# A change to a kernel

A Trainium2 kernel in raw Bass. Each change is traced through the code before it is run; then its result is given, and at the end why.

## The inputs

From the reference program:

~~~python
kernel_name = 'mk_recurrent_d1_jaxref_r8_23be85'
~~~

The reference program's inputs, by name, type and shape:

~~~text
L0_attn_hidden_states: float32 [2, 1024, 512]
L0_attn_w_qkv: float32 [1536, 512]
L0_attn_q_ln_w: float32 [512]
L0_attn_q_ln_b: float32 [512]
L0_attn_k_ln_w: float32 [512]
L0_attn_k_ln_b: float32 [512]
L0_attn_w_out: float32 [512, 512]
L0_ffn_lora_A: float32 [8, 16, 512]
L0_ffn_lora_B: float32 [8, 512, 16]
L0_ffn_W: float32 [512, 512]
L0_ffn_bias: float32 [512]
L0_ffn_lora_weights: float32 [8]
~~~

## The kernel

This version passes the check below. Parts that the changes do not touch are left out, as marked.

~~~python
from contextlib import ExitStack
import concourse.bass as bass
from concourse import mybir
F32 = mybir.dt.float32
F32R = mybir.dt.float32r
BF16 = mybir.dt.bfloat16
ALU = mybir.AluOpType
ACT = mybir.ActivationFunctionType
AX = mybir.AxisListType
P = 128
B, S, D = 2, 1024, 512
H = 32
HD = D // H
DC = D // P
TILES = B * S // P
GT = 4
GROUPS = TILES // GT
# ... lines 18 to 20 left out
NR, LR = 8, 16
LORA_SCALE = 32 / LR
QH = 4
QUADS = B * H // QH
BUFS = 3
PARTS = 3
# ... lines 27 to 30 left out
K_MAX = R_MAX
K_EXP = R_MAX + PARTS
CW = 512
# ... lines 34 to 49 left out
PIECES = max_pieces()
NP = len(PIECES)
NP0 = sum(p[0] < 4 for p in PIECES)
# ... lines 53 to 74 left out
assert SLOTS[3 * U_M0 + 1] >= NP0
def build(nc, x_in, w_qkv, q_w, q_b, k_w, k_b, w_out, lora_a, lora_b, ffn_w, ffn_bias, lora_w, alibi, out):
    with ExitStack() as ctx:
        sem = lambda name: ctx.enter_context(nc.semaphore(name))
        sb = lambda name, shape, dt: ctx.enter_context(nc.sbuf_tensor(name, shape, dt))
        scratch = {(t, part): nc.dram_tensor(f"{t}{part + 1}_scratch", [B, D, S], BF16, kind="Internal").ap()
                   for t in "qk" for part in range(PARTS)}
        bank = [ctx.enter_context(nc.psum_tensor(f"bank{i}", [P, 512], F32)) for i in range(4)]
        score_t = ctx.enter_context(nc.psum_tensor("score_t", [P, 4, 512], F32))
        v_all = sb("v_all", [P, QUADS, SB, QH * HD], F32)
        z_all = sb("z_all", [P, TILES, D], F32)
        ident = sb("ident", [P, P], F32)
        ident_b = sb("ident_b", [P, P], BF16)
        mask_b = sb("mask_b", [P, P], BF16)
        qT0 = sb("qT0", [P, QH, S], BF16)
        kT0 = sb("kT0", [P, QH, S], BF16)
        ones = sb("ones", [PARTS, S], BF16)
        turner = Turner(nc, sem, sb, [bank[2], bank[3]], ident, scratch)
        quad_in = QuadLoads(sem, scratch, alibi, ones)
        project_stage(nc, sem, bank, score_t, turner, quad_in, v_all, z_all, ident, ident_b, mask_b, qT0, kT0, ones,
# ... lines 95 to 98 left out
        attend_stage(nc, sem, bank, score_t, turner, quad_in, qT0, kT0, v_all, ident, ident_b, mask_b, attn, w_out, wo_hi, wo_lo)
        combine_stage(nc, sem, bank, x_in, wo_hi, wo_lo, z_all, attn, ident, out)
class Turner:
    UP = 4
    FULL0, P3_0, STORE0 = 4, 2, 48
    def __init__(self, nc, sem, sb, qk_bank, ident, scratch):
        self.nc, self.qk_bank, self.ident, self.scratch = nc, qk_bank, ident, scratch
        self.qk = [sb(f"qk{i}", [P, 2, 2, D], F32) for i in range(2)]
# ... lines 107 to 112 left out
        self.qk_full = sem("qk_full")
# ... lines 114 to 118 left out
    def tensor(self, pe, n, par, k, pair):
        pe.wait_ge(self.qk_norm, (n >> 2) * 2 + 2)
        pe.wait_ge(self.qk_full, 2 * n - 2 + self.FULL0)
        for x in range(2):
            c = 2 * (k % 2) + x
            for t in range(2):
                mm = pe.transpose(self.qk_bank[par][:, (2 * x + t) * P:(2 * x + t + 1) * P],
                                  self.qk[pair][:, k // 2, t, c * P:(c + 1) * P], self.ident[:, :])
        mm.then_inc(self.qk_turned, 1)
    def scalar(self, act, n, par, k, pair):
# ... lines 129 to 132 left out
        for x in range(2):
            c = 2 * (k % 2) + x
            act.activation(self.full[par][:, x, :], self.qk_bank[par][:, x * 2 * P:(x + 1) * 2 * P], ACT.Identity,
                           bias=self.ln[:, 2 * i + 1, c:c + 1], scale=self.ln[:, 2 * i, c:c + 1]).then_inc(self.qk_full, 1)
        act.wait_ge(self.qk_full, 2 * n + 2 + self.FULL0)
        act.activation(self.part[0][par][:, :, :], self.full[par][:, :, :], ACT.Copy).then_inc(self.qk_p1, 1)
    def gpsimd(self, pool, n, par, k, pair):
        pool.wait_ge(self.qk_p1, n + 1)
        pool.tensor_tensor(self.rest[par][:, :, :], self.full[par][:, :, :], self.part[0][par][:, :, :],
                           ALU.subtract).then_inc(self.qk_rest, 1)
        pool.wait_ge(self.qk_p2, n + 1)
        pool.tensor_tensor(self.part[2][par][:, :, :], self.rest[par][:, :, :], self.part[1][par][:, :, :],
                           ALU.subtract).then_inc(self.qk_p3, 1)
# ... lines 146 to 148 left out
    def sync(self, sp, n, par, k, pair):
        t, c0 = "qk"[k // 2], 2 * (k % 2)
        row, tok = (n >> 4) % B, (n >> 2) % 4
        for x, (ready, start) in enumerate(((self.qk_p1, 0), (self.qk_p2, 0), (self.qk_p3, self.P3_0))):
            sp.wait_ge(ready, n + 1 + start)
            dst = self.scratch[t, x][bass.ds(row, 1), c0 * P:(c0 + 2) * P, bass.ds(tok * 2 * P, 2 * P)]
            sp.dma_start(dst.rearrange("a (c p) t -> p (a c) t", p=P), self.part[x][par][:, :, :])\
              .then_inc(self.qk_store[par], 16)
    def last_pair(self, k):
        return (TILES // 2 - 1) * self.UP + k, k % 2, k, 1
    def stored(self, sp, tiles):
        for par in range(2):
            sp.wait_ge(self.qk_store[par], tiles * 48 + self.STORE0)
class QuadLoads:
    SEM = 16 * 2 * (len(TERMS) + 1)
    def __init__(self, sem, scratch, alibi, ones):
        self.scratch, self.alibi, self.ones = scratch, alibi.bitcast(BF16), ones
        self.loaded = [sem(f"qk_loaded{i}") for i in range(BUFS)]
        self.ones_in = sem("ones_in")
        self.ones_set = sem("ones_set")
    def load(self, sp, n, s, q, k):
        for tile, t in ((k, 1), (q, 0)):
            sp.dma_start(tile[0:N_ALIBI, :, :], self.alibi[t].rearrange("(m h) r s -> m r h s", h=QH)[bass.ds(n % (H // QH), 1)]
                         .rearrange("a r h s -> (a r) h s")).then_inc(self.loaded[s], 16)
            for j, term in enumerate(TERMS):
                src = self.scratch["qk"[t], term[t]].rearrange("b (m h d) s -> (b m) d h s", h=QH, d=HD)
                r0 = R_DOT + HD * j
                sp.dma_start(tile[r0:r0 + HD, :, :], src[bass.ds(n, 1)].rearrange("a d h s -> (a d) h s"))\
                  .then_inc(self.loaded[s], 16)
    def load_ones(self, sp, k):
        sp.dma_start(k[R_MAX:K_EXP, :, :], self.ones[:, :].unsqueeze(1).broadcast_to([PARTS, QH, S])).then_inc(self.ones_in, 16)
def project_stage(nc, sem, bank, score_t, turner, quad_in, v_all, z_all, ident, ident_b, mask_b, qT0, kT0, ones,
                  x_in, w_qkv, q_w, q_b, k_w, k_b, lora_a, lora_b, ffn_w, ffn_bias, lora_w):
    WG = 4
    with ExitStack() as ctx:
        sb = lambda name, shape, dt: ctx.enter_context(nc.sbuf_tensor(name, shape, dt))
        wt_hi = sb("wt_hi", [P, DC, WG * D], F32R)
        wt_lo = sb("wt_lo", [P, DC, WG * D], F32R)
        w_raw = [qT0[:, :, :].bitcast(F32), kT0[:, :, :].bitcast(F32)]
        w_raw += [turner.qk[i][:, :, :, :].rearrange("p a b d -> p (a b) d") for i in range(2)]
        xt = sb("xt", [P, GT, D], F32)
        xT_hi = [sb(f"xT_hi{i}", [P, DC, P], F32R) for i in range(2)]
        xT_lo = [sb(f"xT_lo{i}", [P, DC, P], F32R) for i in range(2)]
        ln_rows = sb("ln_rows", [4 * DC, P], F32)
        qk, qk_norm = turner.qk, turner.qk_norm
        bias_bc = sb("bias_bc", [P, D], F32)
        la = sb("la", [P, D], F32)
        lb = sb("lb", [P, DC, NR * LR], F32)
        lbt = sb("lbt", [P, D], F32)
        lwb = sb("lwb", [P, NR], F32)
        eps = sb("eps", [P, 1], F32)
        st = sb("st", [P, 3, 6], F32)
        mv = sb("mv", [P, 3, 2], F32)
        sd = sb("sd", [P, 3], F32)
        rs = sb("rs", [P, 3], F32)
        consts = sem("consts")
        x_in_sem = [sem(f"x_loaded{i}") for i in range(GT)]
        w_in_sem = [sem(f"w_loaded{i}") for i in range(WG)]
        lora_in = sem("lora_loaded")
        small_in = sem("small_loaded")
        lb_scaled = sem("lora_b_scaled")
        ln_turned = sem("ln_turned")
        ln_scaled = sem("ln_scaled")
        lb_turned = sem("lora_b_turned")
        lbt_ready = sem("lora_bt_ready")
        w_turned = sem("w_turned")
        w_hi_done = sem("w_hi_done")
        w_lo_done = sem("w_lo_done")
# ... lines 217 to 222 left out
        q_out = sem("q_out")
# ... lines 224 to 226 left out
        qk_clip = sem("qk_clip")
# ... lines 228 to 233 left out
        turn_bank = [bank[0], bank[1]]
        out_bank = [score_t[:, i, :] for i in range(4)]
        def prep_bank(n):
            ring = out_bank + [bank[2], bank[3]]
            return ring[n % 6] if n < 3 * DC else bank[2 + n % 2]
        xr = x_in.rearrange("b (t p) d -> (b t) p d", p=P)
        w_src = [w_qkv[g * D:(g + 1) * D, :] for g in range(3)] + [ffn_w]
        UP = turner.UP
        LORA, SMALL = 16 * (1 + DC + 1), 16 * 5
        vt = v_all[:, :, :, :].rearrange("p (b m) k f -> p b m k f", b=B)
        def groups(eng, body):
            body(0, True, False)
            with eng.Fori(1, GROUPS - 1) as g:
                body(g, False, False)
            body(GROUPS - 1, False, True)
        def units(g, t, first, unit):
            if not (first and t < 2):
                for x in range(2):
                    k = 2 * (t % 2) + x
                    unit((g * 2 + t // 2 - 1) * UP + k, k % 2, k, 1 - t // 2)
        with nc.Block() as block:
            @block.sync
            def _(sp):
                def load_w(g):
                    sp.dma_start(w_raw[g], w_src[g].rearrange("(t p) d -> p t d", p=P)).then_inc(w_in_sem[g], 16)
                def load_x(t):
                    sp.dma_start(xt[:, t, :], xr[t]).then_inc(x_in_sem[t], 16)
# ... lines 261 to 274 stand in the diff
                load_x(2)
                load_x(3)
                def body(g, first, last):
                    for t in range(GT):
                        if not last:
                            sp.wait_ge(x_turned, g * GT + t + 1)
                            sp.dma_start(xt[:, t, :], xr[bass.ds(g * GT + GT + t, 1)].rearrange("a p d -> (a p) d")).then_inc(x_in_sem[t], 16)
                        units(g, t, first, lambda *unit: turner.sync(sp, *unit))
                        if last and t == 1:
                            turner.stored(sp, SB)
                            sp.wait_ge(w_turned, 2 * DC)
                            quad_in.load(sp, 0, 0, qT0, kT0)
                            sp.wait_ge(quad_in.ones_set, 1)
                            quad_in.load_ones(sp, kT0)
                groups(sp, body)
            @block.gpsimd
            def _(pool):
                pool.memset(eps[:, :], LN_EPS).then_inc(consts, 1)
                for m, v in ((ident, 0.0), (ident_b, 0.0), (mask_b, 0.0)):
                    pool.memset(m[:, :], v).then_inc(consts, 1)
                pool.wait_ge(consts, 4)
                for m in (ident, ident_b):
                    pool.affine_select(out=m[:, :], in_=m[:, :], compare_op=ALU.not_equal, fill=1.0, base=0,
                                       pattern=[[-1, P]], channel_multiplier=1).then_inc(consts, 1)
                pool.affine_select(out=mask_b[:, :], in_=mask_b[:, :], compare_op=ALU.is_ge, fill=MASKED, base=0,
                                   pattern=[[-1, P]], channel_multiplier=1).then_inc(consts, 1)
                pool.memset(ones[:, :], 1.0).then_inc(quad_in.ones_set, 1)
                pool.sem_inc(turner.qk_p3, turner.P3_0)
                for i in range(2):
                    pool.sem_inc(turner.qk_store[i], turner.STORE0)
                def body(g, first, last):
                    for t in range(GT):
                        units(g, t, first, lambda *unit: turner.gpsimd(pool, *unit))
                groups(pool, body)
            @block.scalar
            def _(act):
                act.sem_inc(turner.qk_full, turner.FULL0)
                def weights_hi(g):
                    for n in range(g * DC, (g + 1) * DC):
                        act.wait_ge(w_turned, n + 1)
                        act.activation(wt_hi[:, n % DC, g * D:(g + 1) * D], prep_bank(n)[:, :], ACT.Copy).then_inc(w_hi_done, 1)
                def x_deviation(n):
                    act.wait_ge(x_stat, n + 1)
                    act.activation(sd[:, 2:3], mv[:, 2, 1:2], ACT.Sqrt, bias=eps[:, 0:1]).then_inc(x_sd, 1)
                def x_split(n, par):
                    act.wait_ge(x_turned, n + 1)
                    act.activation(xT_hi[par][:, :, :], turn_bank[par][:, :].rearrange("p (c t) -> p c t", c=DC),
                                   ACT.Copy).then_inc(x_hi, 1)
                act.wait_ge(consts, 1)
                act.activation(sd[:, 0:1], eps[:, 0:1], ACT.Sqrt)
# ... lines 325 to 331 stand in the diff
                        n = g * GT + t
                        nxt = not (last and t == GT - 1)
# ... lines 334 to 339 stand in the diff
                        act.wait_ge(qk_stat, n + 1)
                        act.activation(sd[:, 0:2], mv[:, 0:2, 1], ACT.Sqrt, bias=eps[:, 0:1]).then_inc(qk_sd, 1)
                        if nxt:
                            x_split(n + 1, (t + 1) % 2)
                groups(act, body)
            @block.tensor
            def _(pe):
                pe.wait_ge(consts, 7)
                def turn_weights(n):
                    g, dc = n // DC, n % DC
# ... lines 350 to 356 stand in the diff
                            mm = pe.transpose(dst[:, t * P:(t + 1) * P], w_raw[g][:, t, dc * P:(dc + 1) * P], ident[:, :])
                    else:
                        pe.wait_ge(lbt_ready, 1)
                        pe.matmul(dst[:, :], la[:, dc * P:(dc + 1) * P], lbt[:, :], start=True, stop=False)
                        for t in range(4):
                            mm = pe.matmul(dst[:, t * P:(t + 1) * P], w_raw[g][:, t, dc * P:(dc + 1) * P], ident[:, :],
                                           start=False, stop=(t == 3))
                    mm.then_inc(w_turned, 1)
                def turn_x(n, t):
                    pe.wait_ge(x_norm, n + 1)
                    for c in range(DC):
                        mm = pe.transpose(turn_bank[t % 2][:, c * P:(c + 1) * P], xt[:, t, c * P:(c + 1) * P], ident[:, :])
                    mm.then_inc(x_turned, 1)
                def project(n, t, which, signal):
                    wcols = slice(which * D, (which + 1) * D)
                    terms = [(xT_hi, wt_hi), (xT_hi, wt_lo), (xT_lo, wt_hi)]
                    for j, (a, w) in enumerate(terms):
                        for c in range(DC):
# ... lines 375 to 390 stand in the diff
                        todo = []
                        units(g, t, first, lambda *args: todo.append(args))
                        pe.wait_ge(x_hi, n + 1)
                        pe.wait_ge(x_lo, n + 1)
# ... lines 395 to 415 stand in the diff
                        if first and t == 0:
                            pe.wait_ge(w_lo_done, WG * DC)
                            pe.wait_ge(ln_scaled, 1)
                        project(n, t, 3, z_out)
                groups(pe, body)
            @block.vector
            def _(v):
                v.sem_inc(qk_clip, 2)
                v.sem_inc(v_done, 1)
                v.sem_inc(z_done, 1)
                CHAIN = 5
                chained = [0]
                def chain(ins, base):
                    chained[0] += 1
                    ins.then_inc(dve, 1)
                    v.wait_ge(dve, base + chained[0])
                def stats(slot, src, base):
                    chain(v.bn_stats(st[:, slot, :], src), base)
                    v.sem_inc(waited, 1)
                    return v.bn_aggr(mv[:, slot, :], st[:, slot, :])
                def x_stats(t, k, base):
                    v.wait_ge(x_in_sem[t], 16 * k)
                    stats(2, xt[:, t, :], base).then_inc(x_stat, 1)
                def x_normalise(n, t, base):
                    v.wait_ge(x_sd, n + 1)
                    chain(v.reciprocal(rs[:, 2:3], sd[:, 2:3]), base)
                    v.tensor_scalar(xt[:, t, :], xt[:, t, :], mv[:, 2, 0:1], rs[:, 2:3], ALU.subtract, ALU.mult).then_inc(x_norm, 1)
                def x_split(n, par):
                    v.wait_ge(x_hi, n + 1)
                    v.tensor_tensor(xT_lo[par][:, :, :], turn_bank[par][:, :].rearrange("p (c t) -> p c t", c=DC),
                                    xT_hi[par][:, :, :].bitcast(F32), ALU.subtract).then_inc(x_lo, 1)
                def weights_lo(g, which=range(DC)):
                    for n in (g * DC + dc for dc in which):
# ... lines 449 to 467 stand in the diff
                        ins = v.tensor_scalar(turner.ln[:, 2 * i:2 * i + 2, :],
                                              out_bank[3][:, 2 * i * DC:2 * (i + 1) * DC].rearrange("p (a c) -> p a c", c=DC),
                                              scale, None, ALU.mult)
                    ins.then_inc(ln_scaled, 1)
                    v.wait_ge(small_in, SMALL)
                before = chained[0]
                def body(g, first, last):
                    for t in range(GT):
                        n = g * GT + t
                        nxt = not (last and t == GT - 1)
                        base = n * CHAIN + before
                        todo = []
                        units(g, t, first, lambda *args: todo.append(args))
                        pair = qk[t // 2]
                        chained[0] = 0
                        if nxt:
                            x_stats((t + 1) % GT, g + 1 + (t + 1) // GT, base)
                        for i, ready in ((0, q_out), (1, k_out)):
                            v.wait_ge(ready, n + 1)
                            v.tensor_scalar(pair[:, i, t % 2, :], out_bank[i], -CLIP, CLIP, ALU.max, ALU.min).then_inc(qk_clip, 1)
                            v.wait_ge(qk_clip, 2 * n + i + 3)
                            agg = stats(i, pair[:, i, t % 2, :], base)
                            if i:
                                agg.then_inc(qk_stat, 1)
# ... lines 492 to 500 stand in the diff
                        half = g >> 1
# ... lines 502 to 507 stand in the diff
                        chain(v.reciprocal(rs[:, 0:2], sd[:, 0:2]), base)
                        for i in range(2):
                            ins = v.tensor_scalar(pair[:, i, t % 2, :], pair[:, i, t % 2, :], mv[:, i, 0:1], rs[:, i:i + 1],
                                                  ALU.subtract, ALU.mult)
                        ins.then_inc(qk_norm, 1)
                        v.wait_ge(z_out, n + 1)
                        v.tensor_tensor(z_all[:, bass.ds(n, 1), :].rearrange("p a d -> p (a d)"), out_bank[3], bias_bc[:, :],
                                        ALU.add).then_inc(z_done, 1)
                groups(v, body)
def attend_stage(nc, sem, bank, score_t, turner, quad_in, qT0, kT0, v_all, ident, ident_b, mask_b, attn, w_out, wo_hi, wo_lo):
    with ExitStack() as ctx:
        sb = lambda name, shape, dt: ctx.enter_context(nc.sbuf_tensor(name, shape, dt))
        qT = [qT0] + [sb(f"qT{i}", [P, QH, S], BF16) for i in range(1, BUFS)]
        kT = [kT0] + [sb(f"kT{i}", [P, QH, S], BF16) for i in range(1, BUFS)]
        vq = [sb(f"vq{i}", [P, SB, QH, 32], F32) for i in range(BUFS)]
        prob = [sb(f"prob{i}", [P, QH, CW], F32) for i in range(3)]
        oT = [sb(f"oT{i}", [P, CW], F32) for i in range(2)]
        top = sb("top", [P, 2, SB, QH], F32)
        mrest = sb("mrest", [P, 4, QH], F32)
        msplit = [sb(f"msplit{i}", [P, 4, QH, PARTS], BF16) for i in range(2)]
        mrow = [sb(f"mrow{i}", [QH * PARTS, CW], BF16) for i in range(2)]
        inv = sb("inv", [P, 4, QH], F32)
        warm = sb("warm", [P, 1], F32)
        wo_raw = turner.qk[0][:, :, :, :].rearrange("p a b d -> p (a b) d")
        score_q = [bank[0], bank[1]]
        score_ring = score_q + [score_t[:, i, :] for i in range(4)]
        out_t = bank[2]
        turn = bank[3]
        turn_b = turn[:, :].bitcast(BF16)
        loaded, LOADS = quad_in.loaded, quad_in.SEM
        quad_free = sem("quad_free")
        v_copied = sem("v_copied")
        piece_out = sem("piece_out")
        piece_max = sem("piece_max")
        top_done = sem("top_done")
        m_split = [sem(f"m_split{c}") for c in range(2)]
        m_chain = sem("m_chain")
        v_filled = sem("v_filled")
        turned = sem("turned")
        turn_free = sem("turn_free")
        m_rows = [sem(f"m_rows{c}") for c in range(2)]
        m_in = [sem(f"m_in{c}") for c in range(2)]
        st_out = sem("st_out")
        exp_done = sem("exp_done")
        pv_done = sem("pv_done")
        o_taken = sem("o_taken")
        inv_done = sem("inv_done")
        wo_in = sem("wo_loaded")
        wo_turned = sem("wo_turned")
# ... lines 557 to 564 stand in the diff
            with eng.Fori(0, QUADS // BUFS - 1) as i:
                for s in range(BUFS):
                    step(i * BUFS + s, s, i, BUFS)
            for n in range(QUADS - QUADS % BUFS - BUFS, QUADS):
                step(n, n % BUFS, n // BUFS, QUADS - 1 - n)
        with nc.Block() as block:
            @block.sync
            def _(sp):
                def send_rows(s, c):
# ... lines 574 to 588 stand in the diff
                    if left >= 2:
                        sp.wait_ge(quad_free, n + FREE0)
                        nxt = (s + 2) % BUFS
                        quad_in.load(sp, n + 2, nxt, qT[nxt], kT[nxt])
                    if left >= 1:
                        sp.wait_ge(m_rows[0], n + 2)
                        send_rows((s + 1) % BUFS, 0)
                quads(sp, step)
                sp.wait_ge(m_in[0], 64 * QUADS)
                sp.wait_ge(m_in[1], 64 * QUADS + ROWS0)
# ... lines 599 to 604 stand in the diff
                def copy_v(n, s):
# ... lines 606 to 612 stand in the diff
                        pool.wait_ge(quad_free, n - 1 + FREE0)
                        copy_v(n + 1, (s + 1) % BUFS)
                quads(pool, step)
            @block.scalar
            def _(act):
                act.sem_inc(exp_done, EXP0)
                def maxima_rows(c, wait_rows, use):
                    act.wait_ge(turned, use)
                    if wait_rows is not None:
# ... lines 622 to 629 stand in the diff
                    act.wait_ge(pv_done, n * NU + last_unit + 1 + PV0)
                    act.activation(oT[c][:, :], out_t[:, :], ACT.Copy).then_inc(o_taken, 1)
                def step(n, s, i, left):
                    for u, (c, kb) in enumerate(UNITS):
                        _, w = unit_cols(c, kb)
                        for j in range(2):
                            act.wait_ge(st_out, n * HU + 2 * u + j + 1)
                            if j == 0:
                                act.wait_ge(pv_done, n * NU + u - 2 + PV0)
                            act.activation(prob[u % 3][:, 2 * j:2 * j + 2, 0:w], score_t[:, 2 * j:2 * j + 2, 0:w],
                                           ACT.Exp).then_inc(exp_done, 1)
                        if left == 0 and u in wo_unit:
                            dc = wo_unit[u]
                            act.wait_ge(wo_turned, dc + 1)
                            act.activation(wo_hi[:, dc, :], score_q[dc % 2][:, :], ACT.Copy).then_inc(wo_hi_done, 1)
                        if u == U_M1:
                            maxima_rows(1, n * 64 + ROWS0, n * 4 + 2)
                        if u == U_M0 and left:
                            maxima_rows(0, n * 64 + 64, n * 4 + 3)
                        if u == 4:
                            take_output(n, 0)
                    take_output(n, 1)
                quads(act, step)
            @block.tensor
            def _(pe):
                pe.sem_inc(pv_done, PV0)
                pe.sem_inc(quad_free, FREE0)
                def piece(q, s, p, ring=score_q):
# ... lines 658 to 660 left out
                    for x in range(nh):
                        h = h0 + x
                        mm = pe.matmul(dst[:, x * w:(x + 1) * w], qT[s][0:K_MAX, h, qb * P:(qb + 1) * P],
                                       kT[s][0:K_MAX, h, kc * CW:kc * CW + w], start=True, stop=(kc != qb // 4))
                        if kc == qb // 4:
                            mm = pe.matmul(dst[:, (x + 1) * w - P:(x + 1) * w], ident_b[:, :], mask_b[:, :],
                                           start=False, stop=True)
                    mm.then_inc(piece_out, 1)
                def turn_maxima(c, q):
                    pe.wait_ge(m_split[c], q + 1)
                    for b in range(4):
                        mm = pe.transpose(turn_b[0:QH * PARTS, b * P:(b + 1) * P],
                                          msplit[c][:, b, :, :].rearrange("p h x -> p (h x)"), ident_b[:, :])
                    mm.then_inc(turned, 1)
                def turn_output(n, c):
                    pe.wait_ge(o_taken, 2 * n + c + 1)
                    for b in range(4):
                        mm = pe.transpose(turn[:, b * P:(b + 1) * P], oT[c][:, b * P:(b + 1) * P], ident[:, :])
                        if c == 1 and b == 0:
                            mm.then_inc(quad_free, 1)
                    mm.then_inc(turned, 1)
                def exponents(n, s, u, j):
# ... lines 683 to 685 left out
                    for h in range(2 * j, 2 * j + 2):
                        mm = pe.matmul(score_t[:, h, 0:w], kT[s][0:K_EXP, h, kb * P:(kb + 1) * P],
                                       qT[s][0:K_EXP, h, q0:q0 + w], start=True, stop=not is_diag(c, kb))
                        if is_diag(c, kb):
                            mm = pe.matmul(score_t[:, h, 0:P], mask_b[:, :], ident_b[:, :], start=False, stop=True)
                    mm.then_inc(st_out, 1)
                def apply_v(n, s, u):
                    c, kb = UNITS[u]
                    q0, w = unit_cols(c, kb)
                    pe.wait_ge(exp_done, n * HU + 2 * u + 2 + EXP0)
                    for h in range(QH):
                        mm = pe.matmul(out_t[32 * h:32 * h + 32, q0 - CW * c:q0 - CW * c + w], vq[s][:, kb, h, :],
                                       prob[u % 3][:, h, 0:w], start=(kb == 0), stop=(kb == 4 * (c + 1) - 1))
                    mm.then_inc(pv_done, 1)
                def turn_out_weights(dc):
                    if dc == 0:
                        pe.wait_ge(wo_in, 16)
                        pe.wait_ge(piece_max, QUADS * NP + PIECE0)
                    if dc >= 2:
                        pe.wait_ge(wo_lo_done, dc - 1)
                    for t in range(4):
                        mm = pe.transpose(score_q[dc % 2][:, t * P:(t + 1) * P], wo_raw[:, t, dc * P:(dc + 1) * P], ident[:, :])
                    mm.then_inc(wo_turned, 1)
                pe.wait_ge(loaded[0], LOADS)
# ... lines 710 to 719 stand in the diff
                    for j in range(2):
                        exponents(n, s, 0, j)
                pe.wait_ge(piece_max, NP + PIECE0)
                first_exponents(0, 0)
                def step(n, s, i, left):
                    pe.wait_ge(v_copied, n + 1)
                    nxt = (s + 1) % BUFS
                    def pieces(slot):
                        if left:
                            for p in slot_pieces(slot):
                                piece(n + 1, nxt, p)
                    for u in range(NU):
                        if UNITS[u] == (1, 0):
                            pe.wait_ge(m_in[1], n * 64 + 64 + ROWS0)
                        if u:
                            exponents(n, s, u, 0)
                        elif left:
                            pe.wait_ge(loaded[nxt], (i + 1 + (s + 1) // BUFS) * LOADS)
                        pieces(3 * u)
                        if u:
                            exponents(n, s, u, 1)
                        pieces(3 * u + 1)
                        if left == 0 and u in wo_unit:
                            turn_out_weights(wo_unit[u])
                        if u == U_M1:
                            pe.wait_ge(m_rows[0], n + 1)
                            pe.wait_ge(turn_free, n * 2 + TURN0)
                            turn_maxima(1, n)
                        if u == U_M0 and left:
                            pe.wait_ge(m_rows[1], n + 1)
# ... lines 750 to 755 left out
                        if u == U_O0:
                            if left:
                                pe.wait_ge(m_rows[0], n + 2)
                            else:
                                pe.wait_ge(m_rows[1], n + 1)
# ... lines 761 to 769 left out
            def _(v):
# ... lines 771 to 777 left out
                def split(q, c, pieces):
# ... lines 779 to 784 left out
                    v.tensor_scalar(one, m, -1.0, None, ALU.mult).then_inc(m_chain, 1)
                    k = (2 * q + c) * 3
                    v.wait_ge(m_chain, k + 1)
                    v.scalar_tensor_tensor(out=mrest[:, :, :], in0=m, scalar=-1.0, in1=one, op0=ALU.mult, op1=ALU.subtract)\
# ... lines 789 to 793 left out
                def normalise(n, c, use):
# ... lines 795 to 799 left out
                    v.tensor_tensor(dst, o[:, :, :, 0:HD], inv[:, :, :].unsqueeze(3).broadcast_to([P, 4, QH, HD]),
                                    ALU.mult).then_inc(turn_free, 1)
                for p in range(NP):
                    maxima(0, p, score_ring)
                    if p in part_after:
                        turner.vector(v, *turner.last_pair(part_after[p]))
                    if p == NP0 - 1:
                        split(0, 0, NP0)
                split(0, 1, NP)
                def step(n, s, i, left):
                    def pieces(slot):
                        if left:
                            for p in slot_pieces(slot):
                                maxima(n + 1, p)
                                if p == NP0 - 1:
                                    split(n + 1, 0, NP0)
# ... lines 816 to 830 left out
def combine_stage(nc, sem, bank, x_in, wo_hi, wo_lo, z_all, attn, ident, out):
    with ExitStack() as ctx:
        sb = lambda name, shape, dt: ctx.enter_context(nc.sbuf_tensor(name, shape, dt))
# ... lines 834 to 841 left out
        turn_bank, out_bank = [bank[0], bank[1]], [bank[2], bank[3]]
# ... lines 843 to 857 left out
        def tiles(eng, step):
            with eng.Fori(0, TILES // TB - 1) as i:
                for t in range(TB):
                    step(i * TB + t, i, t, TB)
            i = TILES // TB - 1
            for t in range(TB):
                step(i * TB + t, i, t, TB - 1 - t)
        with nc.Block() as block:
            @block.sync
            def _(sp):
# ... lines 868 to 875 left out
                for t in range(2):
                    sp.wait_ge(y_stored[t], 16 * TILES // 2 + 16)
# ... lines 878 to 891 left out
            def _(act):
                def cut(n, t):
                    act.wait_ge(a_turned, n + 1 + A0)
                    act.activation(aT_hi[t % 2][:, :, :], turn_bank[t % 2][:, :].rearrange("p (c t) -> p c t", c=DC),
# ... lines 896 to 903 left out
                act.activation(warm[:, :], ident[:, 0:1], ACT.Silu)
                tiles(act, step)
            @block.tensor
            def _(pe):
                pe.sem_inc(a_turned, A0)
                def turn_tile(n, t):
                    pe.wait_ge(staged, n + 1)
                    for c in range(DC):
                        mm = pe.transpose(turn_bank[t % 2][:, c * P:(c + 1) * P], at[t % 2][:, c * P:(c + 1) * P], ident[:, :])
                    mm.then_inc(a_turned, 1)
                turn_tile(0, 0)
                def step(n, i, t, left):
# ... lines 916 to 920 left out
                    for j, (a, w) in enumerate([(aT_hi, wo_hi), (aT_hi, wo_lo), (aT_lo, wo_hi)]):
                        for c in range(DC):
                            mm = pe.matmul(out_bank[t % 2][:, :], a[t % 2][:, c, :], w[:, c, :],
                                           start=(j == 0 and c == 0), stop=(j == 2 and c == DC - 1))
                    mm.then_inc(projected, 1)
                tiles(pe, step)
            @block.vector
            def _(v):
# ... lines 929 to 932 left out
                def cut(n, t):
                    v.wait_ge(a_hi, n + 1)
                    v.tensor_tensor(aT_lo[t % 2][:, :, :], turn_bank[t % 2][:, :].rearrange("p (c t) -> p c t", c=DC),
                                    aT_hi[t % 2][:, :, :].bitcast(F32), ALU.subtract).then_inc(a_lo, 1)
                cut(0, 0)
                def step(n, i, t, left):
# ... lines 939 to 942 left out
                    v.tensor_tensor(prod[t % 2][:, :], out_bank[t % 2][:, :], gate[t % 2][:, :], ALU.mult).then_inc(multiplied, 1)
# ... lines 944 to 984 left out
~~~

## The check

Each version is built for the chip and then run in the instruction-level simulator with its race detector on. The run must end, and the outputs must be finite and agree with the reference within bounds. A version can fail by a data race, a semaphore race, a deadlock, NaN or inf, wrong values, a read of memory that it has not written, or a refusal by the build. The simulator fills memory that was never written with NaN and refuses most reads of bytes that still belong to an earlier tile.

## Change 1, to the kernel above

~~~diff
--- before.py
+++ after.py
@@ -261,14 +261,14 @@
                 load_w(0)
                 load_x(0)
                 load_w(1)
+                load_w(2)
                 for t in range(DC):
                     sp.dma_start(lb[:, t, :].rearrange("p (n r) -> p n r", n=NR),
                                  lora_b[:, t * P:(t + 1) * P, :].rearrange("n p r -> p n r")).then_inc(lora_in, 16)
                 sp.dma_start(lwb[:, :], lora_w.rearrange("(a n) -> a n", a=1).broadcast_to([P, NR])).then_inc(lora_in, 16)
                 sp.dma_start(la[:, :], lora_a.rearrange("n r d -> (n r) d")).then_inc(lora_in, 16)
-                load_w(2)
+                load_x(1)
                 load_w(3)
-                load_x(1)
                 sp.dma_start(bias_bc[:, :], ffn_bias.rearrange("(a n) -> a n", a=1).broadcast_to([P, D])).then_inc(small_in, 16)
                 for i, row in enumerate((q_w, q_b, k_w, k_b)):
                     sp.dma_start(ln_rows[i * DC:(i + 1) * DC, :], row.rearrange("(c p) -> c p", p=P)).then_inc(small_in, 16)
@@ -325,7 +325,6 @@
                 weights_hi(0)
                 x_deviation(0)
                 weights_hi(1)
-                weights_hi(2)
                 x_split(0, 0)
                 def body(g, first, last):
                     for t in range(GT):
@@ -334,6 +333,7 @@
                         if nxt:
                             x_deviation(n + 1)
                         if first and t == 0:
+                            weights_hi(2)
                             weights_hi(3)
                             act.wait_ge(ln_scaled, 1)
                         units(g, t, first, lambda *unit: turner.scalar(act, *unit))
@@ -350,7 +350,7 @@
                     if dc == 0:
                         pe.wait_ge(w_in_sem[g], 16)
                     if n >= 6:
-                        pe.wait_ge(w_lo_done, n - 5 if n < 3 * DC else n - 1 if n >= 3 * DC + 2 else 3 * DC)
+                        pe.wait_ge(w_lo_done, n - 5 if n < 3 * DC else n - 1)
                     dst = prep_bank(n)
                     if g < 3:
                         for t in range(4):
@@ -375,16 +375,20 @@
                             mm = pe.matmul(out_bank[which], a[t % 2][:, c, :], w[:, c, wcols],
                                            start=(j == 0 and c == 0), stop=(j == 2 and c == DC - 1))
                     mm.then_inc(signal, 1)
-                for n in range(2 * DC):
-                    turn_weights(n)
-                pe.wait_ge(lb_scaled, 1)
-                for t in range(DC):
-                    mm = pe.transpose(turn_bank[1][:, t * P:(t + 1) * P], lb[:, t, :], ident[:, :])
-                mm.then_inc(lb_turned, 1)
-                for n in range(2 * DC, 3 * DC):
-                    turn_weights(n)
+                def turn_lora():
+                    pe.wait_ge(lb_scaled, 1)
+                    for t in range(DC):
+                        mm = pe.transpose(turn_bank[1][:, t * P:(t + 1) * P], lb[:, t, :], ident[:, :])
+                    mm.then_inc(lb_turned, 1)
+                def turn_ln():
+                    pe.wait_ge(small_in, SMALL)
+                    pe.transpose(out_bank[3][:, 0:4 * DC], ln_rows[:, :], ident[0:4 * DC, 0:4 * DC]).then_inc(ln_turned, 1)
+                def turn_range(a, b):
+                    for n in range(a, b):
+                        turn_weights(n)
+                turn_range(0, 2 * DC)
                 turn_x(0, 0)
-                pe.wait_ge(w_lo_done, 3 * DC)
+                pe.wait_ge(w_lo_done, 2 * DC)
                 def body(g, first, last):
                     for t in range(GT):
                         n = g * GT + t
@@ -395,21 +399,22 @@
                         pe.wait_ge(qk_clip, 2 * n + 1)
                         project(n, t, 0, q_out)
                         if first and t == 0:
-                            turn_weights(3 * DC)
-                            turn_weights(3 * DC + 1)
+                            turn_lora()
+                            turn_range(2 * DC, 3 * DC)
                         if todo:
                             turner.tensor(pe, *todo[0])
                         pe.wait_ge(qk_clip, 2 * n + 2)
                         project(n, t, 1, k_out)
                         if first and t == 0:
-                            turn_weights(3 * DC + 2)
-                            turn_weights(3 * DC + 3)
-                            pe.wait_ge(small_in, SMALL)
-                            pe.transpose(out_bank[3][:, 0:4 * DC], ln_rows[:, :], ident[0:4 * DC, 0:4 * DC]).then_inc(ln_turned, 1)
+                            turn_range(3 * DC, 3 * DC + 2)
+                            pe.wait_ge(w_lo_done, 3 * DC)
                         if todo:
                             turner.tensor(pe, *todo[1])
                         pe.wait_ge(v_done, n + 1)
                         project(n, t, 2, v_out)
+                        if first and t == 0:
+                            turn_range(3 * DC + 2, WG * DC)
+                            turn_ln()
                         if not (last and t == GT - 1):
                             turn_x(n + 1, (t + 1) % GT)
                         pe.wait_ge(z_done, n + 1)
@@ -449,19 +454,19 @@
                         v.wait_ge(w_hi_done, n + 1)
                         v.tensor_tensor(wt_lo[:, n % DC, g * D:(g + 1) * D], prep_bank(n)[:, :],
                                         wt_hi[:, n % DC, g * D:(g + 1) * D].bitcast(F32), ALU.subtract).then_inc(w_lo_done, 1)
+                def scale_lora():
+                    v.wait_ge(lora_in, LORA)
+                    for t in range(DC):
+                        lbv = lb[:, t, :].rearrange("p (n r) -> p n r", n=NR)
+                        ins = v.tensor_tensor(lbv, lbv, lwb[:, :].unsqueeze(2).broadcast_to([P, NR, LR]), ALU.mult)
+                    ins.then_inc(lb_scaled, 1)
                 weights_lo(0)
                 x_stats(0, 1, 0)
-                v.wait_ge(lora_in, LORA)
-                for t in range(DC):
-                    lbv = lb[:, t, :].rearrange("p (n r) -> p n r", n=NR)
-                    ins = v.tensor_tensor(lbv, lbv, lwb[:, :].unsqueeze(2).broadcast_to([P, NR, LR]), ALU.mult)
-                ins.then_inc(lb_scaled, 1)
-                weights_lo(1)
+                weights_lo(1, range(2))
                 x_normalise(0, 0, 0)
-                v.wait_ge(lb_turned, 1)
-                v.tensor_scalar(lbt[:, :], turn_bank[1][:, :], LORA_SCALE, None, ALU.mult).then_inc(lbt_ready, 1)
-                weights_lo(2)
+                weights_lo(1, range(2, DC))
                 x_split(0, 0)
+                scale_lora()
                 def ln_columns():
                     v.wait_ge(ln_turned, 1)
                     for i, scale in enumerate((HD ** -0.5, 1.0)):
@@ -492,9 +497,12 @@
                             if i == 0 and nxt:
                                 x_normalise(n + 1, (t + 1) % GT, base)
                             if first and t == 0:
-                                weights_lo(3, range(2 * i, 2 * i + 2))
-                                if i == 1:
-                                    ln_columns()
+                                if i == 0:
+                                    v.wait_ge(lb_turned, 1)
+                                    v.tensor_scalar(lbt[:, :], turn_bank[1][:, :], LORA_SCALE, None, ALU.mult).then_inc(lbt_ready, 1)
+                                    weights_lo(2)
+                                else:
+                                    weights_lo(3, range(2))
                             if todo:
                                 turner.vector(v, *todo[i])
                         v.wait_ge(v_out, n + 1)
@@ -502,6 +510,9 @@
                         dst = vt[:, bass.ds(half, 1), :, bass.ds((g % 2) * GT + t, 1), :].rearrange("p a m k f -> p (a m k) f")
                         v.tensor_scalar(dst, out_bank[2].rearrange("p (m f) -> p m f", f=QH * HD), -CLIP, CLIP,
                                         ALU.max, ALU.min).then_inc(v_done, 1)
+                        if first and t == 0:
+                            weights_lo(3, range(2, DC))
+                            ln_columns()
                         if nxt:
                             x_split(n + 1, (t + 1) % 2)
                         v.wait_ge(qk_sd, n + 1)
@@ -557,8 +568,8 @@
         wo_hi_done = sem("wo_hi_done")
         wo_lo_done = sem("wo_lo_done")
         HU = 2 * NU
-        turn_after = {0: 0, 1: 1, 8: 2, 12: 3}
-        part_after = {7: 0, 13: 1, 19: 2, 25: 3}
+        turn_after = {0: 0, 1: 1, 8: 2, 22: 3}
+        part_after = {6: 0, 11: 1, 24: 2, 31: 3}
         EXP0, PIECE0, PV0, FREE0, ROWS0, TURN0 = 2, 6, 3, 2, 64, 1
         wo_unit = {1: 0, 3: 1, 5: 2, 7: 3}
         def quads(eng, step):
@@ -574,15 +585,17 @@
                     for h in range(QH):
                         sp.dma_start(qT[s][R_MAX:K_EXP, h, c * CW:(c + 1) * CW], mrow[c][PARTS * h:PARTS * (h + 1), :])\
                           .then_inc(m_in[c], 16)
+                for k in range(2):
+                    turner.sync(sp, *turner.last_pair(k))
                 quad_in.load(sp, 1, 1, qT[1], kT[1])
                 for s in range(1, BUFS):
                     quad_in.load_ones(sp, kT[s])
-                for k in range(turner.UP):
+                sp.wait_ge(m_rows[0], 1)
+                send_rows(0, 0)
+                for k in range(2, turner.UP):
                     turner.sync(sp, *turner.last_pair(k))
                 turner.stored(sp, TILES)
                 sp.dma_start(wo_raw[:, :, :], w_out.rearrange("(t p) d -> p t d", p=P)).then_inc(wo_in, 16)
-                sp.wait_ge(m_rows[0], 1)
-                send_rows(0, 0)
                 def step(n, s, i, left):
                     sp.wait_ge(m_rows[1], n + 1)
                     send_rows(s, 1)
@@ -599,6 +612,8 @@
             @block.gpsimd
             def _(pool):
                 pool.sem_inc(m_in[1], ROWS0)
+                for k in range(2):
+                    turner.gpsimd(pool, *turner.last_pair(k))
                 for i in range(BUFS):
                     pool.memset(vq[i][:, :, :, :], 1.0).then_inc(v_filled, 1)
                 pool.wait_ge(v_filled, BUFS)
@@ -606,7 +621,7 @@
                     pool.tensor_copy(vq[s][:, :, :, 0:HD], v_all[:, bass.ds(n, 1), :, :]
                                      .rearrange("p a k (h d) -> p (a k) h d", h=QH)).then_inc(v_copied, 1)
                 copy_v(0, 0)
-                for k in range(turner.UP):
+                for k in range(2, turner.UP):
                     turner.gpsimd(pool, *turner.last_pair(k))
                 def step(n, s, i, left):
                     if left:
@@ -622,8 +637,9 @@
                         act.wait_ge(m_in[c], wait_rows)
                     act.activation(mrow[c][:, :], turn_b[0:QH * PARTS, 0:CW], ACT.Copy).then_inc(m_rows[c], 1)
                 for k in range(turner.UP):
+                    if k == 2:
+                        maxima_rows(0, None, 1)
                     turner.scalar(act, *turner.last_pair(k))
-                maxima_rows(0, None, 1)
                 act.activation(warm[:, :], ident[:, 0:1], ACT.Exp)
                 def take_output(n, c):
                     last_unit = 4 * (c + 1) - 1 if c == 0 else NU - 1
@@ -710,10 +726,13 @@
                 for p in range(NP):
                     piece(0, 0, p, score_ring)
                     if p in turn_after:
+                        if turn_after[p] == 3:
+                            pe.wait_ge(m_rows[0], 1)
                         turner.tensor(pe, *turner.last_pair(turn_after[p]))
-                    if p == NP0 + 10:
-                        pe.wait_ge(turner.qk_full, turner.UP * TILES + turner.FULL0)
+                    if p == NP0 + 3:
+                        pe.wait_ge(turner.qk_full, turner.UP * TILES - 4 + turner.FULL0)
                         turn_maxima(0, 0)
+                pe.wait_ge(turner.qk_full, turner.UP * TILES + turner.FULL0)
                 pe.wait_ge(quad_in.ones_in, 16 * BUFS)
                 def first_exponents(n, s):
                     pe.wait_ge(m_in[0], n * 64 + 64)
~~~

### Trace

1. Hunks in order.
 - sync, project: `load_w(2)` moves ahead of the lora loads and `load_x(1)` ahead of `load_w(3)`. Touches w_raw[2], xt[:,1], w_in_sem[2], x_in_sem[1].
 - scalar: `weights_hi(2)` moves from the prologue into body n=0, after `x_deviation(1)`.
 - tensor, `turn_weights`: the wait for n>=12 becomes w_lo_done >= n-1.
 - tensor, order: prologue turns n=0..7 and x tile 0. Body n=0 runs project q, lora turn, n=8..11, project k, n=12,13, project v, n=14,15, ln turn. Banks: out_bank[2], out_bank[3], bank[1], bank[2], bank[3].
 - vector: `weights_lo(1)` is split around `x_normalise`, and `scale_lora` follows `x_split(0,0)`. lbt and `weights_lo(2)` move after the q clip, `weights_lo(3)` is split, and `ln_columns` moves after the v clip.
 - attend: turn_after and part_after change. Units 0,1 of the last pair move earlier on sync and gpsimd. `maxima_rows(0, None, 1)` moves before unit 2, `turn_maxima(0, 0)` to p == NP0+3, `send_rows(0, 0)` before unit 2's stores.

2. Are the ring banks free when turned? With `ring[n % 6]`, n=8 uses out_bank[2], 9 out_bank[3], 10 bank[2], 11 bank[3]. Their waits w_lo_done >= 3, 4, 5, 6 cover the previous users n=2, 3, 4, 5. n=12 uses bank[2] and waits 11, so n=10 is read. n=13 waits 12 (n=11), n=14 waits 13 (n=12), n=15 waits 14 (n=13). Each bank's earlier reader has finished.

3. Do the projections meet these banks? Project q writes out_bank[0], last used by n=6, and `pe.wait_ge(w_lo_done, 2 * DC)` gives 8. Project k writes out_bank[1] (n=7), covered too. Project v writes out_bank[2] after `pe.wait_ge(w_lo_done, 3 * DC)`, which also covers its weights. Project z waits 16 and ln_scaled before out_bank[3]. The lora turn uses bank[1]; turn_weights(12) waits lbt_ready before `turn_x(1, 1)` reuses it. No bank conflict here.

4. Can the new order deadlock?
 - Vector reaches `scale_lora` before waiting q_out, so PE's `pe.wait_ge(lb_scaled, 1)` is met.
 - PE turns lora, vector makes lbt, PE turns 8..11, scalar copies them in `weights_hi(2)`, and vector finishes `weights_lo(2)` at 12.
 - Project k needs only qk_clip >= 2, the initial value. n=12,13 need 11 and 12.
 - Vector takes k_out, then w_lo_done 13 and 14. PE projects v on v_done 1, then n=14,15 need 13 and 14.
 - Vector takes v_out, finishes 16, and `ln_columns` gets ln_turned. Scalar leaves `act.wait_ge(ln_scaled, 1)`, and qk_stat 1 is already posted.
 - turn_x(1,1) needs x_norm 2, which comes before vector's lora wait. Its x_sd 2 comes from `x_deviation(1)`, before `weights_hi(2)`.
 No cycle.

5. Do the chain counts hold? The prologue still chains twice (bn_stats, reciprocal), so `before` is 2. A body pass with nxt chains five times: x bn_stats, q bn_stats, reciprocal of x, k bn_stats, reciprocal of q/k. `scale_lora` adds none. The dve targets are unchanged.

6. Who owns the raw weights that are now read inside the body? w_raw[0] and w_raw[1] are qT0 and kT0, and g=0,1 are turned in the prologue. For the others: `w_raw += [turner.qk[i][:, :, :, :].rearrange("p a b d -> p (a b) d") for i in range(2)]`. So w_raw[2] is turner.qk[0] and w_raw[3] is turner.qk[1]. Row (a b)=0 of w_raw[2] is qk[0][:,0,0,:], 512 floats per partition.

7. What writes qk[0] in body n=0? Vector has `pair = qk[t // 2]`, so t=0 gives qk[0]. For i=0:
 `v.wait_ge(ready, n + 1)` with ready = q_out, value 1, then
 `v.tensor_scalar(pair[:, i, t % 2, :], out_bank[i], -CLIP, CLIP, ...)`, which writes qk[0][:,0,0,:], that is w_raw[2][:,0,:].
 The wait for q_out is met when PE's project(0,0,0) ends.

8. When does PE read those bytes? Right after project q: `turn_lora()`, then `turn_range(2 * DC, 3 * DC)`. Each n=8..11 runs `pe.transpose(dst[:, t * P:(t + 1) * P], w_raw[g][:, t, dc * P:(dc + 1) * P], ident[:, :])` with g=2 and t=0..3. Its t=0 reads w_raw[2][:,0,dc*128:(dc+1)*128], so over four n the whole clipped row is read.

9. Does a semaphore order the pair? Vector's clip waits on q_out, which PE raises before n=8..11, so it does not wait for those reads. PE's waits from project q to n=8 are lb_scaled 1 (raised by vector before the body), w_in_sem[2] 16 and w_lo_done 3, none following the clip. lb_turned is waited by vector only after the clip, `stats` and `x_normalise`. Nothing orders the write at q_out against the reads. The order that would save the weights, reads first, is excluded only on paper: vector may clip while PE is in the lora transposes, and then the v weights' row block t=0 holds q values.

10. Did the old order close it? There n=8..11 stood before `turn_x(0, 0)` and before project q on PE, so q_out 1 implied those reads were over. The move removes that implication. The Trainium skill's overview calls the engines independent processors and unsynchronised access to the same memory a real hazard.

11. Is the same true for w_raw[3]? qk[1] is first written at t=2, after q_out 3, and PE turned n=12..15 in n=0. Closed. The k clip at t=0 writes qk[0][:,1,0,:] after k_out 1, which follows n=8..11 on PE. Also closed.

12. Attend stage, briefly. `turn_maxima(0, 0)` writes bank[3] after qk_full reaches UP*TILES-4+FULL0. Unit k=3 (par 1, bank[3]) then waits `pe.wait_ge(m_rows[0], 1)`, raised by scalar's `maxima_rows` before unit 2. Scalar needs turned 1 from NP0+3, before p=22 only if NP0+3 < 22; max_pieces is left out, so this stays open and does not decide.

13. Weighing: the attend stage comes later and shows no certain fault. The unordered pair of vector's first q clip and PE's transposes of w_raw[2] is present on every schedule, in the first tile. Wrong v weights would follow, but the detector meets the accesses first. The forecast is a data race on turner.qk[0].

Verdict before the run: it fails with a data race (chance of passing: 3 in 100).

### Result

The version failed with a data race.

~~~text
RaceCondition: Single-core race (core 0)
WRITE(qk0) without proper synchronization with prior op READ(qk0) which is PE instruction #53, but this WRITE is only synchronized with PE instructions through #48.
Prior Instruction I-1008 :  PE Matmult wait:S[w_lo_done]>=3 out=[dt.float32@score_t_set+1024:[[2048, 128], [1, 128]]] in=[dt.float32@ident_set:[[128, 128], [1, 128]], dt.float32@qk0_set:[[2048, 128], [1, 128]]] start_tensor_calc=True stop_tensor_calc=True is_transpose=True tile_size=(128, 128) tile_position=(0, 0) 
Current Instruction I-2055 : DVE TensorScalarPtr wait:S[q_out]>=1 out=[dt.float32@qk0_set:[[2048, 128], [1, 512]]] in=[dt.float32@score_t_set:[[2048, 128], [1, 512]], -8, 8] op0=AluOpType.max reverse0=False op1=AluOpType.min reverse1=False apply_transpose=False is_tensor_scalar_addr=False is_scalar_tensor_tensor=False is_tensor_tensor_scan=False negate_second_output=False  update:S[qk_clip]++1
~~~

## Trying a fix

Steps 6 to 9 found this: the q clip I-2055 waits only `q_out` 1, PE instruction #48, while transpose #53 still reads `qk0`, i.e. `w_raw[2]`. Group 2 needs storage untouched until its late turns end; the last four `z_all` tiles, unwritten until n=12, keep the new order.

~~~diff
--- before.py
+++ after.py
@@ -186,5 +186,5 @@
         wt_lo = sb("wt_lo", [P, DC, WG * D], F32R)
         w_raw = [qT0[:, :, :].bitcast(F32), kT0[:, :, :].bitcast(F32)]
-        w_raw += [turner.qk[i][:, :, :, :].rearrange("p a b d -> p (a b) d") for i in range(2)]
+        w_raw += [z_all[:, TILES - DC:TILES, :], turner.qk[1][:, :, :, :].rearrange("p a b d -> p (a b) d")]
         xt = sb("xt", [P, GT, D], F32)
         xT_hi = [sb(f"xT_hi{i}", [P, DC, P], F32R) for i in range(2)]
~~~

`z_all[:, 12:16, :]` is an F32 block of the same [128, 4, 512] shape and adds no space. Its first vector write waits `z_out` 13, long after PE has waited `w_in_sem[2]` and read n=8..11, so both the transposes and the DMA `load_w(2)` are ordered. `w_raw[3]` stays in `qk[1]`, first written after `q_out` 3. The remaining risk is the attend reordering, partly resting on left-out lines; its printed waits look sound. Chance of passing: 87 in 100.

The patched version passed the check.

The passing run confirms that the race is gone and no further fault shows in the simulator; the patched version was not run on a chip. The patch cures the fault: group 2's load and transposes no longer share bytes with any clip. It adds no wait and gives up no part of the change, only using four `z_all` tiles early. By reading alone (not run), a wait for `w_turned` 12 before the first q clip would also order it after those reads and the load behind them.

## Why change 1 failed

The rule that decides the case: a write must be synchronised with an earlier read of the same bytes. It comes from the message. In the passing kernel the turns n=8..11 stood before the first projection, so the clip's wait implied that they were done.

A chip would be exposed too (not run): the skill's overview says engines run in parallel unless a semaphore orders them. A clip that lands first puts q values into the v weights.

The trace in hindsight. The forecast was right, and steps 6 to 10 decided it. One phrase in step 9 is false: reads first "is excluded only on paper". Nothing excludes that order: n=8..11 wait for w_lo_done 3 to 6 and w_in_sem[2], after the lora turn's lb_scaled, and none of these needs the clip. Step 13's "Wrong v weights would follow" therefore holds only when the clip lands before a read. Step 12 left open NP0+3 against 22 because `max_pieces` is left out; the patched version leaves the attend stage as the change made it and passes, so no deadlock arises there.

To carry over. When an engine's reads are moved past the instruction whose semaphore releases another engine, list every buffer that those reads alias and check that each later writer is still ordered, directly or through other waits, after the reads and the loads behind them.
